# A change to a kernel

A Trainium2 kernel in raw Bass. Each change is traced through the code before it is run; then its result is given, and at the end why.

## The inputs

From the reference program:

~~~python
kernel_name = 'mk_gnn_preln_d2_gnn_r8_3482e6'
~~~

The reference program's inputs, by name, type and shape:

~~~text
x: float32 [6250, 512]
src: int32 [100000]
dst: int32 [100000]
edge_attr_4: float32 [100000, 4]
edge_attr_8: float32 [100000, 8]
L0_gnn_Wk: float32 [512, 256]
L0_gnn_bk: float32 [256]
L0_gnn_Wq: float32 [512, 256]
L0_gnn_bq: float32 [256]
L0_gnn_Wv: float32 [512, 256]
L0_gnn_bv: float32 [256]
L0_gnn_Wa: float32 [256, 512]
L0_gnn_ba: float32 [512]
L0_gnn_Wf: float32 [512, 512]
L0_gnn_bf: float32 [512]
L1_gnn_W_up0: float32 [128, 128]
L1_gnn_W_up1: float32 [128, 128]
L1_gnn_W_mlp1: float32 [8, 64]
L1_gnn_W_mlp2: float32 [64, 64]
L1_gnn_W_mlp3: float32 [64, 64]
L1_gnn_W_mlp4: float32 [64, 512]
L1_gnn_W_out0: float32 [256, 128]
L1_gnn_W_out1: float32 [256, 128]
~~~

## The kernel

This version passes the check below. Parts that the changes do not touch are left out, as marked.

~~~python
from contextlib import ExitStack
import concourse.bass as bass
from concourse import mybir
ALU = mybir.AluOpType
ACT = mybir.ActivationFunctionType
AX = mybir.AxisListType
F32 = mybir.dt.float32
F32R = mybir.dt.float32r
BF16 = mybir.dt.bfloat16
I32 = mybir.dt.int32
P = 128
D = 512
# ... lines 13 to 15 left out
MUL = 128
HID = 64
RB = 8
MW = 8 * MUL
U = 4
# ... lines 21 to 25 left out
SILU_2MOM = 1.679177
# ... lines 27 to 31 left out
def after(eng, sem, value):
    if not isinstance(value, int) or value > 0:
        eng.wait_ge(sem, value)
def held(eng, passed):
    eng.sem_inc(passed, 1)
def software_pipeline(eng, tiles, unroll, stages):
    rounds = tiles // unroll
    assert rounds > -(-max(lag for lag, _ in stages) // unroll)
    start = 1 + -(-max(lag for lag, _ in stages) // unroll)
    for t in range(start * unroll):
        for lag, stage in stages:
            if t >= lag:
                stage((t - lag) // unroll, (t - lag) % unroll)
    with eng.Fori(start, rounds) as i:
        for j in range(unroll):
            for lag, stage in stages:
                back = (j - lag) // unroll
                stage(i + back if back else i, (j - lag) % unroll)
    for t in range(rounds * unroll, tiles + max(lag for lag, _ in stages)):
        for lag, stage in stages:
            if t - lag < tiles:
                stage((t - lag) // unroll, (t - lag) % unroll)
def straight_pipeline(count, stages):
    for step in range(count + max(lag for lag, _ in stages)):
        for lag, stage in stages:
            if 0 <= step - lag < count:
                stage(step - lag)
# ... lines 59 to 64 left out
class Space:
    def __init__(self, nc, ctx, prefix):
        self.nc, self.ctx, self.prefix = nc, ctx, prefix
    def sb(self, name, shape, dt=F32):
        return self.ctx.enter_context(self.nc.sbuf_tensor(self.prefix + name, shape, dt))
    def ps(self, name, shape):
        return self.ctx.enter_context(self.nc.psum_tensor(self.prefix + name, shape, F32))
    def sem(self, name):
        return self.ctx.enter_context(self.nc.semaphore(self.prefix + name))
    def cleared_sem(self, name):
        return self.nc.alloc_semaphore(name=self.prefix + name)
def build_setup(nc, w, dram, n_rows, groups):
    half_groups = groups // 2
    with ExitStack() as ctx:
# ... lines 79 to 88 left out
        offset = s.sb("offset", [half_groups, 2, U])
# ... lines 90 to 92 left out
        spans = s.sb("spans", [1, groups * U], I32)
# ... lines 94 to 105 left out
        def _(sync):
# ... lines 107 to 121 left out
            for name, tile, ready in (("offset", offset_i, offset_i_ready), ("start", start, start_ready),
                                      ("span", span_i, span_ready)):
# ... lines 124 to 127 left out
            sync.dma_start(w["base"][:, :], dram["base"].to_broadcast([P, groups])).then_inc(base_in, 16)
            sync.dma_start(w["start"][:, :], dram["start"].to_broadcast([P, groups * U])).then_inc(base_in, 16)
# ... lines 130 to 132 left out
        def _(act):
# ... lines 134 to 138 left out
            for half in range(2):
                lo, hi = half * HID, (half + 1) * HID
                act.dma_start(mlp4[lo:hi, :], dram["L1_gnn_W_mlp4"]).then_inc(loaded, 16)
                act.dma_start(w["mlp1"][half * RB:(half + 1) * RB, lo:hi], dram["L1_gnn_W_mlp1"]).then_inc(loaded, 16)
                act.dma_start(w["mlp2"][lo:hi, lo:hi], dram["L1_gnn_W_mlp2"]).then_inc(loaded, 16)
                for copy in range(2):
                    act.dma_start(w["mlp3"][lo:hi, half, copy * HID:(copy + 1) * HID], dram["L1_gnn_W_mlp3"]).then_inc(loaded, 16)
            act.wait_ge(loaded, 16 * N_LOADED)
        @block.gpsimd
        def _(pool):
            pool.memset(w["mlp1"][:, :], 0.0).then_inc(cleared, 1)
            pool.memset(w["mlp2"][:, :], 0.0).then_inc(cleared, 1)
            pool.memset(w["mlp3"][:, :, :], 0.0).then_inc(cleared, 1)
# ... lines 152 to 162 left out
        def _(dve):
# ... lines 164 to 173 left out
            dve.tensor_tensor(from_base[:, :, :], least[:, :, :], group_base, ALU.subtract).then_inc(from_base_ready, 1)
            dve.wait_ge(from_base_ready, 1)
            dve.tensor_scalar(offset[:, :, :], from_base[:, :, :], float(P - SPAN), None, ALU.min).then_inc(offset_ready, 1)
# ... lines 177 to 180 left out
            dve.tensor_tensor(span_i[:, :, :], most[:, :, :], start[:, :, :], ALU.subtract).then_inc(span_ready, 1)
# ... lines 182 to 193 left out
            dve.tensor_tensor(w["wqkv_lo"][:, :, :], wqkv[:, :, :], w["wqkv_hi"][:, :, :].bitcast(F32), ALU.subtract)
            dve.tensor_tensor(w["mlp4_lo"][:, :], mlp4[:, :], w["mlp4_hi"][:, :].bitcast(F32), ALU.subtract)
            k = (SILU_2MOM / HID ** 0.5) / (2 * MUL) ** 0.5 / 10.0
            for c, factor in enumerate((k, k / 3.0 ** 0.5, k, k)):
                dve.tensor_scalar(w["wout"][:, c, :], wout[:, c, :], factor, None, ALU.mult)
def build_order(nc, w, dram, n_rows, n_edges):
    columns = n_edges // P
    groups = n_edges // (U * P)
    half_groups = groups // 2
    buckets = n_rows // BUCKET
    with ExitStack() as ctx:
# ... lines 205 to 226 left out
        spans = s.sb("spans", [1, groups], I32)
        widest = s.sb("widest", [1, 1])
        both = s.sb("both", [1, 1])
        ps_total = s.ps("ps_total", [P, buckets])
        ps_later = s.ps("ps_later", [P, buckets])
# ... lines 232 to 237 left out
        def _(sync):
# ... lines 239 to 246 left out
            sync.dma_start(w["src_base"][:, :], dram["src_base"].to_broadcast([P, groups])).then_inc(base_in, 16)
# ... lines 248 to 267 left out
        def _(dve):
# ... lines 269 to 274 left out
            for n in range(buckets):
                after(dve, counted, n - 1)
                dve.tensor_scalar(member[:, n % 2, :], bucket[:, :], float(n), None, ALU.is_equal, ALU.add,
# ... lines 278 to 283 left out
            dve.tensor_tensor(begin[:, :], upto[:, :], total[:, :], ALU.subtract).then_inc(begun, 1)
# ... lines 285 to 295 left out
            dve.tensor_tensor(span[:, :], of_edge[:, :, 1], of_edge[:, :, 0], ALU.subtract).then_inc(located, 1)
            dve.tensor_scalar(base[:, :], of_edge[:, :, 0], float(BUCKET), float(w["last_base"]), ALU.mult,
# ... lines 298 to 302 left out
            for n in range(buckets):
                after(dve, placed, n - 1)
                dve.tensor_scalar(member[:, n % 2, :], bucket[:, :], float(n), None, ALU.is_equal).then_inc(member_ready, 1)
# ... lines 306 to 314 left out
            dve.wait_ge(widest_ready, 1)
            dve.tensor_scalar(both[:, :], widest[:, :], float(SPAN // 2), w["widest"][:, 0:1], ALU.mult,
                              ALU.max).then_inc(widest_ready, 1)
            dve.wait_ge(widest_ready, 2)
            dve.tensor_scalar(w["wide"][:, :], both[:, :], float(SPAN), None, ALU.is_ge)
# ... lines 320 to 325 stand in the diff
        h = s.sb("h", [P, 2, D])
        hT_hi = s.sb("hT_hi", [P, 2, D], F32R)
        hT_lo = s.sb("hT_lo", [P, 2, D], F32R)
        q_out = s.sb("q_out", [P, 2, HD])
        kv_out = s.sb("kv_out", [P, 2, 2 * HD])
        stats = s.sb("stats", [P, 2, 6])
        mv = s.sb("mv", [P, 2, 2])
# ... lines 333 to 341 stand in the diff
        zeroed = s.sem("zeroed")
        (stats_ready, mv_ready, std_ready, rstd_ready, shift_ready, h_ready, xh_ready, turned, hi_ready, lo_ready,
         multiplied, q_ready, kv_ready) = (s.sem(n) for n in (
             "stats_ready", "mv_ready", "std_ready", "rstd_ready", "shift_ready", "h_ready", "xh_ready", "turned",
             "hi_ready", "lo_ready", "multiplied", "q_ready", "kv_ready"))
        dve_passed = s.sem("dve_passed")
        sorted_out = [s.sem(f"sorted_out{n}") for n in range(8)]
        block = ctx.enter_context(nc.Block())
        @block.sync
        def _(sync):
            def load(i, n):
                t, j = 4 * i + n, n % 2
                after(sync, xh_ready, t - 3)
# ... lines 355 to 359 left out
                sync.dma_start(dram["msg_rows_t"][t, :, :], w["zeros"][:, :]).then_inc(zeroed, 16)
            def store(i, n):
                t, j = 4 * i + n, n % 2
                after(sync, q_ready, t + 1)
                sync.dma_start(dram["q_tab_t"][t, :, :], q_out[:, j, :]).then_inc(out_q[j], 16)
# ... lines 365 to 370 stand in the diff
                sync.wait_ge(out_kv[j], 16 * tiles // 2)
        @block.vector
        def _(dve):
            def moments(i, n):
                t, j = 4 * i + n, n % 2
# ... lines 376 to 390 left out
            def subtract_high(i, n):
                t, j = 4 * i + n, n % 2
                dve.wait_ge(hi_ready, t + 1)
                after(dve, multiplied, t - 1)
                dve.tensor_tensor(hT_lo[:, j, :], ps_t[j][:, :], hT_hi[:, j, :].bitcast(F32),
                                  ALU.subtract).then_inc(lo_ready, 1)
            def add_bias(i, n):
                t, j = 4 * i + n, n % 2
                dve.wait_ge(multiplied, t + 1)
                after(dve, out_q[j], 16 * (2 * i + n // 2))
                dve.tensor_tensor(q_out[:, j, :], ps_q[j][:, :], w["bqkv"][:, 0:HD], ALU.add).then_inc(q_ready, 1)
                after(dve, out_kv[j], 16 * (2 * i + n // 2))
                dve.tensor_tensor(kv_out[:, j, :], ps_kv[j][:, :], w["bqkv"][:, HD:3 * HD],
                                  ALU.add).then_inc(kv_ready, 1)
            def add_residual(i, n):
                t, j = 4 * i + n, n % 2
# ... lines 407 to 412 stand in the diff
                t, j = 4 * i + n, n % 2
                act.wait_ge(mv_ready, t + 1)
                after(act, rstd_ready, t - 1)
                act.activation(std[:, j, :], mv[:, j, 1:2], ACT.Sqrt, bias=w["eps"][:, :]).then_inc(std_ready, 1)
            def normalise(i, n):
# ... lines 418 to 420 left out
                after(act, xh_ready, t - 1)
                act.activation(h[:, j, :], x[:, n, :], ACT.Relu, bias=shift[:, j, :],
                               scale=rstd[:, j, :]).then_inc(h_ready, 1)
            def copy_turned(i, n):
                t, j = 4 * i + n, n % 2
                act.wait_ge(turned, t + 1)
# ... lines 427 to 432 stand in the diff
                after(pool, sorted_out[t % 8], 16 * (t // 8))
                pool.indirect_dma_start(dram["record"], bass.IndirectOffsetOnAxis(ap=w["spot"][:, t:t + 1], axis=0),
                                        w["record"][:, t, :], None).then_inc(sorted_out[t % 8], 16)
            for n in range(8):
                pool.wait_ge(sorted_out[n], 16 * (columns // 8))
        @block.tensor
        def _(pe):
            def turn(i, n):
                t, j = 4 * i + n, n % 2
                pe.wait_ge(h_ready, t + 1)
                after(pe, lo_ready, t - 1)
                for c in range(D // P):
                    last = pe.transpose(ps_t[j][:, c * P:(c + 1) * P], h[:, j, c * P:(c + 1) * P], w["ident"][:, :])
                last.then_inc(turned, 1)
            def multiply(i, n):
                t, j = 4 * i + n, n % 2
                pe.wait_ge(lo_ready, t + 1)
                after(pe, q_ready, t - 1)
                after(pe, kv_ready, t - 1)
                for out, lo, hi in ((ps_q[j], 0, HD), (ps_kv[j], HD, 3 * HD)):
                    for c in range(D // P):
                        high, low = (part[:, j, c * P:(c + 1) * P] for part in (hT_hi, hT_lo))
                        w_high, w_low = (w[part][:, c, lo:hi] for part in ("wqkv_hi", "wqkv_lo"))
                        pe.matmul(out[:, :], high, w_high, start=(c == 0), stop=False)
                        pe.matmul(out[:, :], high, w_low, start=False, stop=False)
# ... lines 458 to 463 stand in the diff
    G2 = 2 * U
    with ExitStack() as ctx:
        s = Space(nc, ctx, "at_")
        recv = s.sb("recv", [P, 2, U], I32)
# ... lines 468 to 488 left out
        ps_q = s.ps("ps_q", [P, 2, U, HD])
        ps_b = s.ps("ps_b", [P, U, D])
# ... lines 491 to 493 left out
        gathered = [s.sem(f"gathered{n}") for n in range(3)]
        record_in = [s.sem(f"record_in{n}") for n in range(4)]
        idx_in = record_in[0:2]
        window_in = [s.sem(f"window_in{n}") for n in range(3)]
        scattered = [s.sem(f"scattered{r}") for r in range(NREP)]
        (place_ready, same_ready, turned, near_t_ready, spread, prod_ready, score_ready, earlier_ready, rank_ready,
         first_ready, row_f_ready, row_ready, exp_ready, msg_ready, summed, sums_ready, passed) = (s.sem(n) for n in (
             "place_ready", "same_ready", "turned", "near_t_ready", "spread", "prod_ready", "score_ready",
             "earlier_ready", "rank_ready", "first_ready", "row_f_ready", "row_ready", "exp_ready",
             "msg_ready", "summed", "sums_ready", "passed"))
        block = ctx.enter_context(nc.Block())
        def scatters_done(eng, i, slot):
# ... lines 506 to 508 left out
            eng.wait_ge(scattered[r], 16 * ((G2 // NREP) * i + slot // NREP + 1))
        def sync_program(sync, windowed):
# ... lines 511 to 535 left out
            if windowed:
                straight_pipeline(groups, [(0, load_records), (1, load_window)])
            else:
                software_pipeline(sync, tiles, G2, [(0, load)])
        def pool_program(pool, windowed):
# ... lines 541 to 551 left out
            def scatter(i, slot):
                b, u = slot // U, slot % U
                r = slot % NREP
                k = G2 * i + slot
                pool.wait_ge(sums_ready, k + 1)
                after(pool, scattered[r], 16 * ((G2 // NREP) * i + slot // NREP))
# ... lines 558 to 573 left out
            if windowed:
                straight_pipeline(groups, [(0, gather_sorted), (2, add_window)])
                pool.wait_ge(scattered[0], 16 * groups)
            else:
                software_pipeline(pool, tiles, G2, [(0, gather), (10, scatter)])
                for r in range(NREP):
                    pool.wait_ge(scattered[r], 16 * tiles // NREP)
        def vector_program(dve, windowed):
            def attend(i, slot):
# ... lines 583 to 587 left out
                after(dve, summed, U * (g - 1))
# ... lines 589 to 591 left out
                dve.tensor_scalar(off[:, :], recv[:, b, :], w["spare_f"][:, 0:1], None, ALU.subtract).then_inc(place_ready, 1)
# ... lines 593 to 614 left out
                for u in range(U):
                    last = dve.tensor_tensor(
# ... lines 617 to 619 left out
                last.then_inc(msg_ready, 1)
            def find_near(g):
                dve.wait_ge(record_in[g % 4], 16 * (g // 4 + 1))
                after(dve, same_ready, g)
                dve.tensor_scalar(place[:, :], record[:, g % 4, :, 0], w["src_base"][:, g:g + 1], None,
                                  ALU.subtract).then_inc(place_ready, 1)
                dve.wait_ge(place_ready, g + 1)
                after(dve, summed, g - 2)
# ... lines 628 to 639 left out
            def weigh_values(g):
                b = g % 2
                dve.wait_ge(exp_ready, g + 1)
                after(dve, summed, g - 1)
# ... lines 644 to 646 left out
            if windowed:
                straight_pipeline(groups, [(1, score_edges), (0, find_near), (1, weigh_values)])
            else:
                software_pipeline(dve, tiles, G2, [(U, attend)])
        def scalar_program(act, windowed):
            def exponentials(i, slot):
# ... lines 653 to 657 left out
                after(act, summed, U * (g - 1))
                act.activation(m[:, b, :, HD:AW], score[:, b, :].rearrange("p (u h) -> p u h", h=H),
                               ACT.Exp, scale=float(DK) ** -0.5).then_inc(exp_ready, 1)
            def copy_sums(i, slot):
                b, u = slot // U, slot % U
                k = G2 * i + slot
                act.wait_ge(summed, k + 1)
# ... lines 665 to 670 left out
            def window_exponentials(g):
                act.wait_ge(score_ready, g + 1)
                after(act, summed, g - 1)
                act.activation(m[:, g % 2, :, HD:AW], score[:, g % 2, :].rearrange("p (u h) -> p u h", h=H),
                               ACT.Exp, scale=float(DK) ** -0.5).then_inc(exp_ready, 1)
            def copy_window(g):
                act.wait_ge(summed, g + 1)
                after(act, scattered[0], 16 * (g - 1))
                act.copy(sums[:, g % 2, 0, :], ps_window[g % 2]).then_inc(sums_ready, 1)
            if windowed:
                straight_pipeline(groups, [(1, window_exponentials), (2, copy_window), (0, copy_turned)])
            else:
                software_pipeline(act, tiles, G2, [(U, exponentials), (G2, copy_sums)])
        def tensor_program(pe, windowed):
            def add_up(i, slot):
                b, u = slot // U, slot % U
                g = 2 * i + b
                k = G2 * i + slot
# ... lines 689 to 692 left out
                pe.matmul(ps_sum[u], same[:, b, u, :], m[:, b, u, :], start=True, stop=True).then_inc(summed, 1)
            def turn_near(g):
                pe.wait_ge(same_ready, g + 1)
                after(pe, near_t_ready, g - 1)
                for u in range(U):
                    last = pe.transpose(ps_turned[g % 2][:, u * P:(u + 1) * P], near[:, g % 3, u, :], w["ident"][:, :])
                last.then_inc(turned, 1)
# ... lines 700 to 706 left out
            def add_window(g):
                pe.wait_ge(msg_ready, g + 1)
                after(pe, sums_ready, g - 1)
                for u in range(U):
                    last = pe.matmul(ps_window[g % 2], near[:, g % 3, u, :], m[:, g % 2, u, :],
                                     start=(u == 0), stop=(u == U - 1))
                last.then_inc(summed, 1)
            if windowed:
                straight_pipeline(groups, [(2, add_window), (1, spread_queries), (0, turn_near)])
            else:
                software_pipeline(pe, tiles, G2, [(G2, add_up)])
# ... lines 718 to 732 left out
def build_update(nc, w, dram, n_rows):
    tiles = n_rows // P
    with ExitStack() as ctx:
# ... lines 736 to 757 left out
        ps_a = s.ps("ps_a", [P, HD])
        ps_1 = [s.ps(f"ps_1{j}", [P, 4 * P]) for j in range(2)]
        ps_2 = [s.ps(f"ps_2{j}", [P, D]) for j in range(2)]
        ps_h = s.ps("ps_h", [P, D])
        ps_s = [s.ps(f"ps_s{j}", [P, D]) for j in range(2)]
        part_in = [s.sem(f"part_in{j}") for j in range(2)]
        out_s = [s.sem(f"out_s{j}") for j in range(2)]
        names = ("tot_ready", "empty_ready", "den_ready", "rden_ready", "a_ready", "a_turned", "aT_ready", "multiplied1",
                 "r1T_ready", "hi_ready", "lo_ready", "wf_split", "multiplied2", "dense_ready", "x2_ready", "stats_ready", "mv_ready", "std_ready",
                 "rstd_ready", "shift_ready", "h_ready", "h_turned", "hT_ready", "multiplied3", "s_ready")
        (tot_ready, empty_ready, den_ready, rden_ready, a_ready, a_turned, aT_ready, multiplied1, r1T_ready,
         hi_ready, lo_ready, wf_split, multiplied2, dense_ready, x2_ready, stats_ready, mv_ready, std_ready, rstd_ready, shift_ready, h_ready,
         h_turned, hT_ready, multiplied3, s_ready) = (s.sem(n) for n in names)
        dve_passed = s.sem("dve_passed")
        block = ctx.enter_context(nc.Block())
        @block.sync
        def _(sync):
# ... lines 775 to 783 left out
            software_pipeline(sync, tiles, 2, [(0, load), (12, store)])
# ... lines 785 to 787 left out
        def _(dve):
            dve.tensor_copy(wf_hi[:, :, :], w["wf"][:, :, :]).then_inc(wf_split, 1)
            dve.wait_ge(wf_split, 1)
            dve.tensor_tensor(wf_lo[:, :, :], w["wf"][:, :, :], wf_hi[:, :, :].bitcast(F32), ALU.subtract).then_inc(wf_split, 1)
            def subtract_high(i, j):
# ... lines 793 to 795 left out
                dve.tensor_tensor(r1T_lo[:, j, :, :], r1T[:, j, :, :], r1T_hi[:, j, :, :].bitcast(F32),
                                  ALU.subtract).then_inc(lo_ready, 1)
# ... lines 798 to 836 left out
            def copy_turned(i, j):
# ... lines 838 to 840 left out
                dve.tensor_copy(hT[:, j, :], ps_h[:, :]).then_inc(hT_ready, 1)
            software_pipeline(dve, tiles, 2, [(9, copy_turned), (6, scales), (0, normalise_sums), (3, subtract_high), (5, add_residual)])
        @block.scalar
        def _(act):
# ... lines 845 to 849 left out
            def relu1(i, j):
                t = 2 * i + j
                act.wait_ge(multiplied1, t + 1)
                after(act, lo_ready, t - 1)
# ... lines 854 to 866 left out
            def normalise(i, j):
# ... lines 868 to 870 left out
                act.activation(h[:, j, 0, :], w["xh"][:, t, 0:MUL], ACT.Relu, bias=shift[:, j, :],
                               scale=rstd[:, j, :]).then_inc(h_ready, 1)
                act.activation(h[:, j, 1:4, :], w["xh"][:, t, MUL:D].rearrange("p (u m) -> p m u", m=3), ACT.Relu,
                               bias=shift[:, j, :], scale=rstd[:, j, :]).then_inc(h_ready, 1)
            def copy_s(i, j):
# ... lines 876 to 878 left out
                act.mul(s_out[:, j, :], ps_s[j][:, :], float(MUL) ** -0.5).then_inc(s_ready, 1)
            software_pipeline(act, tiles, 2, [(6, deviation), (1, copy_aT), (3, round_r1T), (2, relu1), (11, copy_s), (7, normalise)])
        @block.tensor
        def _(pe):
            pe.wait_ge(wf_split, 2)
            def turn_a(i, j):
# ... lines 885 to 887 left out
                for c in range(2):
                    last = pe.transpose(ps_a[:, c * P:(c + 1) * P], a[:, j, c * P:(c + 1) * P], w["ident"][:, :])
                last.then_inc(a_turned, 1)
            def layer1(i, j):
                t = 2 * i + j
                pe.wait_ge(aT_ready, t + 1)
                after(pe, r1T_ready, 4 * (t - 1))
                for o in range(4):
                    for c in range(2):
                        last = pe.matmul(ps_1[j][:, o * P:(o + 1) * P], w["wa"][:, c, o * P:(o + 1) * P], aT[:, j, c, :],
                                         start=(c == 0), stop=(c == 1))
                last.then_inc(multiplied1, 1)
            def layer2(i, j):
                t = 2 * i + j
                pe.wait_ge(lo_ready, t + 1)
                after(pe, dense_ready, t - 1)
                for c in range(4):
                    pe.matmul(ps_2[j][:, :], r1T_hi[:, j, c, :], wf_hi[:, c, :], start=(c == 0), stop=False)
                    pe.matmul(ps_2[j][:, :], r1T_hi[:, j, c, :], wf_lo[:, c, :], start=False, stop=False)
                    last = pe.matmul(ps_2[j][:, :], r1T_lo[:, j, c, :], wf_hi[:, c, :], start=False, stop=(c == 3))
                last.then_inc(multiplied2, 1)
            def turn_h(i, j):
# ... lines 910 to 912 left out
                for c in range(4):
                    last = pe.transpose(ps_h[:, c * P:(c + 1) * P], h[:, j, c, :], w["ident"][:, :])
                last.then_inc(h_turned, 1)
            def up(i, j):
# ... lines 917 to 919 left out
                for c in range(4):
                    last = pe.matmul(ps_s[j][:, c * P:(c + 1) * P], hT[:, j, c * P:(c + 1) * P],
                                     w["wup"][:, min(c, 1), :], start=True, stop=True)
                last.then_inc(multiplied3, 1)
            software_pipeline(pe, tiles, 2, [(1, turn_a), (2, layer1), (4, layer2), (10, up), (8, turn_h)])
def build_messages(nc, w, dram, n_edges):
    tiles = n_edges // P
    G2 = 2 * U
    with ExitStack() as ctx:
        s = Space(nc, ctx, "ms_")
        send = s.sb("send", [P, 2, U], I32)
# ... lines 931 to 940 stand in the diff
        to_y = s.sb("to_y", [P, 2, U, 4, P])
        place = s.sb("place", [P, 2, U])
        near = s.sb("near", [P, 2, U, PAD + SPAN])
        near_y = s.sb("near_y", [P, 2, U, 4 * (PAD + SPAN) + PAD])
        earlier = s.sb("earlier", [P, U, P])
# ... lines 946 to 948 left out
        row_f = s.sb("row_f", [P, U])
        row = [s.sb(f"row{n}", [P, 1], I32) for n in range(G2)]
        dot1 = s.sb("dot1", [P, 2, MUL])
        dot2 = s.sb("dot2", [P, MUL])
# ... lines 953 to 971 stand in the diff
            return near_y[:, b, :, PAD:].rearrange("p u (m c) -> p u m c", m=4)[:, :, :, 0:SPAN]
        def sync_program(sync, windowed):
            def load(i, slot):
                if slot % U:
# ... lines 976 to 984 stand in the diff
                    after(sync, row_f_ready, g - 1)
                held(sync, passed)
                after(sync, to_y_ready, g - 1)
                held(sync, passed)
# ... lines 989 to 998 left out
            software_pipeline(sync, tiles, G2, [(0, load)])
        def indices_in(eng, i, b, windowed):
            eng.wait_ge(idx_in[b], (48 if windowed else 64) * (i + 1))
        def pool_program(pool, windowed):
            def gather(i, slot):
                b, u = slot // U, slot % U
                k = G2 * i + slot
                if u == 0:
                    indices_in(pool, i, b, windowed)
                after(pool, prods_ready, k - G2 + 1)
# ... lines 1009 to 1011 left out
            def add_to_rows(i, slot):
                k = G2 * i + slot
# ... lines 1014 to 1029 left out
            if windowed:
                software_pipeline(pool, tiles, G2, [(0, gather), (G2, add_to_window)])
                pool.wait_ge(scattered, 16 * tiles // U)
            else:
                software_pipeline(pool, tiles, G2, [(0, gather), (7, add_to_rows)])
                pool.wait_ge(scattered, 16 * tiles)
        def vector_program(dve, windowed):
            def receivers(i, slot):
# ... lines 1038 to 1042 left out
                dve.tensor_tensor(place[:, b, :], recv[:, b, :], w["start"][:, bass.ds(g * U, U)],
                                  ALU.subtract).then_inc(place_ready, 1)
                dve.wait_ge(place_ready, g + 1)
                after(dve, summed, U * (g - 1))
# ... lines 1047 to 1051 left out
            def shared_receivers(i, slot):
# ... lines 1053 to 1057 left out
                after(dve, summed, U * (g - 1))
# ... lines 1059 to 1068 left out
                dve.tensor_scalar(off[:, :], recv[:, b, :], w["spare_f"][:, 0:1], None, ALU.subtract).then_inc(off_ready, 1)
                dve.wait_ge(rank_ready, g + 1)
                dve.tensor_scalar(first[:, :], rank[:, :], 0.0, None, ALU.is_equal).then_inc(first_ready, 1)
                dve.wait_ge(first_ready, g + 1)
                dve.wait_ge(off_ready, g + 1)
                dve.tensor_tensor(row_f[:, :], first[:, :], off[:, :], ALU.mult).then_inc(row_f_ready, 1)
                dve.wait_ge(row_f_ready, g + 1)
                for u in range(U):
# ... lines 1077 to 1090 stand in the diff
                dve.wait_ge(gathered[slot], 16 * (i + 1))
                dve.wait_ge(dot1_ready, k + 1)
                after(dve, dot_ready, k)
                dve.scalar_tensor_tensor(out=dot2[:, :], in0=node[:, slot, 2, :], scalar=y[:, b, u, 2:3], in1=dot1[:, j, :],
                                         op0=ALU.mult, op1=ALU.add).then_inc(dot2_ready, 1)
# ... lines 1096 to 1099 left out
            def products(i, slot):
                j = slot % 2
                k = G2 * i + slot
                dve.wait_ge(weighed, k + 1)
                after(dve, summed, k - 1)
# ... lines 1105 to 1108 left out
                                  node[:, slot, 1:4, :], ALU.mult)
                dve.wait_ge(dot_ready, k + 1)
                dve.tensor_tensor(prods[:, j, 5, :], wts[:, 3, :], dot[:, j, :], ALU.mult).then_inc(prods_ready, 1)
            if windowed:
                dve.memset(near[:, :, :, :].rearrange("p b u c -> p (b u c)"), 0.0).then_inc(padded, 1)
# ... lines 1114 to 1140 stand in the diff
                if u == 0:
                    indices_in(act, i, b, windowed)
                act.wait_ge(gathered[slot], 16 * (i + 1))
                after(act, dot2_ready, k - 1)
                act.activation(dot1[:, j, :], node[:, slot, 1, :], ACT.Copy, scale=y[:, b, u, 1:2]).then_inc(dot1_ready, 1)
            def copy_group(i, slot):
# ... lines 1147 to 1150 left out
                act.wait_ge(summed, U * (g + 1))
                after(act, scattered, 16 * (g - 1))
                for half in range(2):
                    act.copy(sums[:, b, :].rearrange("p (n k) -> p k n", k=8)[:, half * 4:(half + 1) * 4, :],
                             ps_m[b][:, half * D:(half + 1) * D].rearrange("p (k n) -> p k n", k=4)).then_inc(sums_ready, 1)
            def copy_tile(i, slot):
                k = G2 * i + slot
                act.wait_ge(summed, k + 1)
                after(act, scattered, 16 * (k - 1))
                for half in range(2):
# ... lines 1161 to 1194 stand in the diff
                pe.matmul(ps_w[slot % 2][:, :], parts, w["mlp4_lo"][:, :],
                          start=False, stop=True).then_inc(weighed, 1)
            def add_up(i, slot):
                b, u, j = slot // U, slot % U, slot % 2
                g = 2 * i + b
                k = G2 * i + slot
                if u == 0:
# ... lines 1202 to 1209 left out
                pe.matmul(ps_m[j][:, 7 * MUL:8 * MUL], to[:, b, u, :], prods[:, j, 5, :],
                          start=True, stop=True).then_inc(summed, 1)
            def add_up_window(i, slot):
                b, u, j = slot // U, slot % U, slot % 2
                g = 2 * i + b
                k = G2 * i + slot
                if u == 0:
                    after(pe, sums_ready, 2 * (g - 1))
                    for half in range(2):
                        pe.matmul(ps_m[b][:, half * D:(half + 1) * D], w["zero"][:, 0:P], w["zero"][:, :],
# ... lines 1220 to 1226 left out
                for block_of_row in range(3):
                    add(block_of_row * P, block_of_row, near_y[:, b, u, PAD:2 * PAD + SPAN])
                add(3 * P - PAD, 3, near_y[:, b, u, 0:PAD + SPAN])
                pe.matmul(ps_m[b][:, 4 * P:7 * P].rearrange("p (k n) -> p k n", k=3)[:, :, bass.ds(offset, SPAN)],
                          prods[:, j, 4, :], planes(b)[:, u, 1:4, :], start=False, stop=(u == U - 1),
# ... lines 1232 to 1238 stand in the diff
        @block.gpsimd
        def _(pool):
            by_path(pool, w["wide"], pool_program)
        @block.vector
        def _(dve):
# ... lines 1244 to 1250 left out
def build_output(nc, w, dram, n_rows):
    tiles = n_rows // P
    TERMS = [((0, 0), (7, 1)), ((4, 2), (1, 3)), ((5, 2), (2, 3)), ((6, 2), (3, 3))]
    with ExitStack() as ctx:
# ... lines 1255 to 1258 left out
        ps_t = [s.ps(f"ps_t{n}", [P, D]) for n in range(4)]
        ps_o = [s.ps(f"ps_o{n}", [P, D]) for n in range(4)]
        tot_in = [s.sem(f"tot_in{n}") for n in range(4)]
        stored = [s.sem(f"stored{j}") for j in range(2)]
        turned, totT_ready, multiplied, out_ready = (s.sem(n) for n in (
            "turned", "totT_ready", "multiplied", "out_ready"))
        block = ctx.enter_context(nc.Block())
        def sync_program(sync, windowed):
            def load(i, n):
                t = 4 * i + n
                if windowed:
                    after(sync, multiplied, t - 3)
# ... lines 1271 to 1278 left out
            software_pipeline(sync, tiles, 4, [(0, load), (4, store)])
            for j in range(2):
                sync.wait_ge(stored[j], 16 * tiles // 2)
        def vector_program(dve, windowed):
            def add_residual(i, n):
                t = 4 * i + n
                dve.wait_ge(multiplied, t + 1)
# ... lines 1286 to 1291 left out
            software_pipeline(dve, tiles, 4, [(0, add_residual)])
        def scalar_program(act, windowed):
            def copy_turned(i, n):
                t = 4 * i + n
                for half in range(2):
                    act.wait_ge(turned, 2 * t + half + 1)
                    after(act, multiplied, t - 1)
                    act.copy(totT[:, n % 2, half * D:(half + 1) * D], ps_t[2 * (n % 2) + half][:, :]).then_inc(totT_ready, 1)
            if not windowed:
                software_pipeline(act, tiles, 4, [(0, copy_turned)])
        def tensor_program(pe, windowed):
            def turn(i, n):
# ... lines 1304 to 1306 left out
                for half in range(2):
                    for c in range(4):
                        last = pe.transpose(ps_t[2 * (n % 2) + half][:, c * P:(c + 1) * P],
                                            tot[:, n, half * D + c * P:half * D + (c + 1) * P], w["ident"][:, :])
                    last.then_inc(turned, 1)
            def multiply(i, n):
# ... lines 1313 to 1320 left out
                for o, terms in enumerate(TERMS):
                    for a, (block_of_row, weight) in enumerate(terms):
                        last = pe.matmul(ps_o[n][:, o * MUL:(o + 1) * MUL], by_block[:, block_of_row, :],
                                         w["wout"][:, weight, :], start=(a == 0), stop=(a == 1))
                last.then_inc(multiplied, 1)
            software_pipeline(pe, tiles, 4, [(0, multiply)] if windowed else [(0, turn), (1, multiply)])
# ... lines 1327 to 1338 left out
def build(nc, dram, n_rows, n_edges):
    groups = n_edges // (U * P)
    def scratch(name, shape, dt=F32):
        return nc.dram_tensor(name, shape, dt, kind="Internal").ap()
    dram["q_tab"] = scratch("q_tab", (n_rows, HD))
    dram["kv_tab"] = scratch("kv_tab", (n_rows, 2 * HD))
    dram["s_tab"] = scratch("s_tab", (n_rows, D))
    dram["att_sum"] = [scratch(f"att_sum{r}", (n_rows, AW)) for r in range(NREP)]
    msg_sum = scratch("msg_sum", (n_rows * MW,))
    dram["msg_rows"] = msg_sum.rearrange("(n k) -> n k", k=MW)
    dram["msg_cols"] = msg_sum.rearrange("(c k) -> c k", c=P)
    dram["base"] = scratch("base", (1, groups), I32)
# ... lines 1351 to 1356 stand in the diff
    dram["span"] = scratch("span", (1, groups * U), I32)
    by_tile = "(t p) n -> t p n"
    for name in ("q_tab", "kv_tab", "s_tab", "msg_rows", "out"):
        dram[name + "_t"] = dram[name].rearrange(by_tile, p=P)
    dram["att_sum_t"] = [table.rearrange(by_tile, p=P) for table in dram["att_sum"]]
    with ExitStack() as ctx:
        s = Space(nc, ctx, "w_")
        w = {
            "xh": s.sb("xh", [P, n_rows // P, D]),
            "mlp1": s.sb("mlp1", [2 * RB, P]),
            "mlp2": s.sb("mlp2", [P, P]),
            "mlp3": s.sb("mlp3", [P, 2, P]),
# ... lines 1369 to 1372 left out
            "before": s.sb("before", [P, P]),
            "iota_f": s.sb("iota_f", [P, P]),
            "spare_f": s.sb("spare_f", [P, 1]),
            "base": s.sb("base", [P, groups], I32),
            "start": s.sb("start", [P, groups * U]),
            "offset": s.sb("offset", [1, groups * U], I32),
            "zero": s.sb("zero", [P, 4 * MUL], BF16),
            "src_base": s.sb("src_base", [P, groups], I32),
# ... lines 1381 to 1384 left out
        with ExitStack() as first_layer:
# ... lines 1386 to 1394 left out
            with ExitStack() as projection:
                s = Space(nc, projection, "w_")
                w |= {
# ... lines 1398 to 1401 left out
                    "record": s.sb("record", [P, n_edges // P, 2], I32),
                    "spot": s.sb("spot", [P, n_edges // P], I32),
                }
                with nc.cleanup_on_exit():
                    build_setup(nc, w, dram, n_rows, groups)
                    build_order(nc, w, dram, n_rows, n_edges)
                build_project(nc, w, dram, n_rows, n_edges)
            build_attention(nc, w, dram, n_edges)
            build_update(nc, w, dram, n_rows)
        build_messages(nc, w, dram, n_edges)
# ... lines 1412 to 1415 left out
def layout(inputs):
# ... lines 1417 to 1420 left out
    n_rows, n_edges = node_rows(n), edge_rows(e)
    groups = n_edges // (U * P)
# ... lines 1423 to 1426 left out
    for name, a in (("src", src), ("dst", dst)):
        full = np.full(n_edges, n, a.dtype)
        full[:e] = a
        arrays[name + "_row"] = full.reshape(groups, 1, U * P)
        arrays[name + "_col"] = np.ascontiguousarray(full.reshape(groups, U, P).transpose(0, 2, 1))
    y = np.asarray(inputs["edge_attr_4"])
    full = np.zeros((n_edges, 4), y.dtype)
    full[:e] = y
    arrays["y"] = np.ascontiguousarray(full.reshape(groups, U, P, 4).transpose(0, 2, 1, 3)).reshape(groups, P, U * 4)
    radial = np.asarray(inputs["edge_attr_8"])
    full = np.zeros((n_edges, RB), radial.dtype)
    full[:e] = radial
    arrays["radial"] = np.ascontiguousarray(
        full.reshape(groups, 2, 2 * P, RB).transpose(0, 1, 3, 2)).reshape(groups, 2 * RB, 2 * P)
    return arrays, n_rows, n_edges
def kernel(**inputs):
# ... lines 1443 to 1445 left out
    arrays, n_rows, n_edges = layout(inputs)
    nc = bacc.Bacc("TRN2", target_bir_lowering=False, num_devices=1)
    dram, by_name = {}, {}
    for name, a in arrays.items():
        by_name[f"in_{name}"] = a
        dram[name] = nc.dram_tensor(f"in_{name}", a.shape, mybir.dt.from_np(a.dtype), kind="ExternalInput").ap()
    dram["out"] = nc.dram_tensor("out", (n_rows, D), F32, kind="ExternalOutput").ap()
    build(nc, dram, n_rows, n_edges)
    result = run_bass_kernel_spmd(nc, [by_name], core_ids=[0])
    return result.results[0]["out"][:np.asarray(inputs["x"]).shape[0]]
~~~

## The check

Each version is built for the chip and then run in the instruction-level simulator with its race detector on. The run must end, and the outputs must be finite and agree with the reference within bounds. A version can fail by a data race, a semaphore race, a deadlock, NaN or inf, wrong values, a read of memory that it has not written, or a refusal by the build. The simulator fills memory that was never written with NaN and refuses most reads of bytes that still belong to an earlier tile. The race detector takes semaphore waits and drains, with what follows from them, as order. Queue order serves between TensorE's matmuls and transposes, except in the row-tile case below; on another engine it does not order a compute instruction's write after an earlier compute instruction's read, whatever the distance. It also counts as data races, when nothing orders them, two engines on one PSUM bank and 32-partition quadrant, reads included; two matmuls from different row tiles of one tiling mode into one bank and quadrant; and two Pool instructions in which different Q7 cores both read or both write the same 16 partitions, the cores being counted from each operand's start partition. A wait on an engine's compute instruction covers its earlier compute instructions. Most reads of SBUF or PSUM bytes last written under another tensor's name are refused, padding included.

## Change 1, to the kernel above

~~~diff
--- before.py
+++ after.py
@@ -320,6 +320,7 @@
 def build_project(nc, w, dram, n_rows, n_edges):
     tiles = n_rows // P
     columns = n_edges // P
+    groups = n_edges // (U * P)
     with ExitStack() as ctx:
         s = Space(nc, ctx, "pj_")
         x = s.sb("x", [P, 4, D])
@@ -333,9 +334,20 @@
         std = s.sb("std", [P, 2, 1])
         rstd = s.sb("rstd", [P, 2, 1])
         shift = s.sb("shift", [P, 2, 1])
+        radial = s.sb("radial", [2 * RB, 4, 2 * P])
+        h3 = x[:, 0:2, :]
+        h1 = x[:, 2, :].rearrange("p (b e) -> p b e", b=2)
+        h2 = x[:, 3, :].rearrange("p (b e) -> p b e", b=2)
+        parts = [hT_hi[:, 0, :], hT_hi[:, 1, :], hT_lo[:, 0, :], hT_lo[:, 1, :]]
         ps_t = [s.ps(f"ps_t{j}", [P, D]) for j in range(2)]
         ps_q = [s.ps(f"ps_q{j}", [P, HD]) for j in range(2)]
         ps_kv = [s.ps(f"ps_kv{j}", [P, 2 * HD]) for j in range(2)]
+        ps_hidden = [ps_t[0][:, n * 2 * P:(n + 1) * 2 * P] for n in range(2)]
+        ps_last = ps_kv
+        radial_in = [s.sem(f"radial_in{n}") for n in range(4)]
+        parts_out = [s.sem(f"parts_out{n}") for n in range(4)]
+        (hidden1, hidden2, hidden3, h1_ready, h2_ready, h3_ready, parts_ready) = (s.sem(n) for n in (
+            "hidden1", "hidden2", "hidden3", "h1_ready", "h2_ready", "h3_ready", "parts_ready"))
         x_in = [s.sem(f"x_in{n}") for n in range(4)]
         out_q = [s.sem(f"out_q{j}") for j in range(2)]
         out_kv = [s.sem(f"out_kv{j}") for j in range(2)]
@@ -365,6 +377,17 @@
                 after(sync, kv_ready, t + 1)
                 sync.dma_start(dram["kv_tab_t"][t, :, :], kv_out[:, j, :]).then_inc(out_kv[j], 16)
             software_pipeline(sync, tiles, 4, [(0, load), (0, clear), (7, store)])
+            def load_radial(g):
+                n = g % 4
+                after(sync, hidden1, g - 3)
+                sync.dma_start(radial[:, n, :], dram["radial"][g, :, :]).then_inc(radial_in[n], 16)
+            def store_parts(g):
+                n = g % 4
+                sync.wait_ge(parts_ready, g + 1)
+                sync.dma_start(dram["parts"][g, :, :], parts[n]).then_inc(parts_out[n], 16)
+            straight_pipeline(groups, [(0, load_radial), (3, store_parts)])
+            for n in range(4):
+                sync.wait_ge(parts_out[n], 16 * len(range(n, groups, 4)))
             sync.wait_ge(zeroed, 16 * (NREP + 1) * tiles)
             for j in range(2):
                 sync.wait_ge(out_q[j], 16 * tiles // 2)
@@ -407,6 +430,11 @@
                 dve.wait_ge(h_ready, t + 1)
                 dve.tensor_tensor(w["xh"][:, t, :], x[:, n, :], h[:, j, :], ALU.add).then_inc(xh_ready, 1)
             software_pipeline(dve, tiles, 4, [(1, scales), (3, add_residual), (4, subtract_high), (6, add_bias), (0, moments)])
+            def split_h3(g):
+                dve.wait_ge(h3_ready, g + 1)
+                dve.tensor_tensor(parts[g % 4][HID:P, :], h3[HID:P, g % 2, :], parts[g % 4][HID:P, :].bitcast(F32),
+                                  ALU.subtract).then_inc(parts_ready, 1)
+            straight_pipeline(groups, [(0, split_h3)])
         @block.scalar
         def _(act):
             def deviation(i, n):
@@ -427,6 +455,26 @@
                 after(act, multiplied, t - 1)
                 act.copy(hT_hi[:, j, :], ps_t[j][:, :]).then_inc(hi_ready, 1)
             software_pipeline(act, tiles, 4, [(1, deviation), (4, copy_turned), (2, normalise)])
+            def silu1(g):
+                act.wait_ge(hidden1, g + 1)
+                after(act, hidden2, g - 1)
+                act.activation(h1[:, g % 2, :], ps_hidden[0], ACT.Silu, scale=float(RB) ** -0.5).then_inc(h1_ready, 1)
+            def silu2(g):
+                act.wait_ge(hidden2, g + 1)
+                after(act, hidden3, g - 1)
+                act.activation(h2[:, g % 2, :], ps_hidden[1], ACT.Silu,
+                               scale=SILU_2MOM * float(HID) ** -0.5).then_inc(h2_ready, 1)
+            def silu3(g):
+                act.wait_ge(hidden3, g + 1)
+                if g >= 4:
+                    act.wait_ge(parts_out[g % 4], 16 * (g // 4))
+                act.activation(parts[g % 4], ps_last[g % 2][:, :], ACT.Silu, scale=SILU_2MOM * float(HID) ** -0.5)
+                after(act, parts_ready, g - 1)
+                act.activation(h3[HID:P, g % 2, :], ps_last[g % 2][HID:P, :], ACT.Silu,
+                               scale=SILU_2MOM * float(HID) ** -0.5).then_inc(h3_ready, 1)
+            act.wait_ge(xh_ready, tiles)
+            act.wait_ge(multiplied, tiles)
+            straight_pipeline(groups, [(2, silu3), (1, silu2), (0, silu1)])
         @block.gpsimd
         def _(pool):
             for t in range(columns):
@@ -458,6 +506,24 @@
                         last = pe.matmul(out[:, :], low, w_high, start=False, stop=(c == D // P - 1))
                 last.then_inc(multiplied, 1)
             software_pipeline(pe, tiles, 4, [(5, multiply), (3, turn)])
+            def layer1(g):
+                pe.wait_ge(radial_in[g % 4], 16 * (g // 4 + 1))
+                after(pe, h1_ready, g)
+                pe.matmul(ps_hidden[0], w["mlp1"][:, :], radial[:, g % 4, :], start=True, stop=True).then_inc(hidden1, 1)
+            def layer2(g):
+                pe.wait_ge(h1_ready, g + 1)
+                after(pe, h2_ready, g)
+                pe.matmul(ps_hidden[1], w["mlp2"][:, :], h1[:, g % 2, :], start=True, stop=True).then_inc(hidden2, 1)
+            def layer3(g):
+                pe.wait_ge(h2_ready, g + 1)
+                after(pe, h3_ready, g - 1)
+                for half in range(2):
+                    last = pe.matmul(ps_last[g % 2][:, half * 2 * P:(half + 1) * 2 * P], w["mlp3"][:, half, :], h2[:, g % 2, :],
+                                     start=True, stop=True)
+                last.then_inc(hidden3, 1)
+            pe.wait_ge(lo_ready, tiles)
+            pe.wait_ge(kv_ready, tiles)
+            straight_pipeline(groups, [(2, layer3), (1, layer2), (0, layer1)])
 def build_attention(nc, w, dram, n_edges):
     tiles = n_edges // P
     groups = tiles // U
@@ -931,10 +997,6 @@
         recv = s.sb("recv", [P, 2, U], I32)
         recv_row = s.sb("recv_row", [P, 2, U, P], I32)
         y = s.sb("y", [P, 2, U, 4])
-        radial = s.sb("radial", [2 * RB, 2, 2 * P])
-        h1 = s.sb("h1", [P, 2 * P])
-        h2 = s.sb("h2", [P, 2 * P])
-        h3 = s.sb("h3", [P, 2, U * P])
         h3_parts = s.sb("h3_parts", [P, 2, U * P], F32R)
         node = s.sb("node", [P, G2, 4, MUL])
         to = s.sb("to", [P, 2, U, P])
@@ -953,19 +1015,18 @@
         dot = s.sb("dot", [P, 2, MUL])
         prods = s.sb("prods", [P, 2, 6, MUL])
         sums = s.sb("sums", [P, 2, MW])
-        ps_h = [s.ps(f"ps_h{n}", [P, U * P]) for n in range(2)]
         ps_w = [s.ps(f"ps_w{n}", [P, 4 * MUL]) for n in range(2)]
         ps_m = [s.ps(f"ps_m{n}", [P, MW]) for n in range(2)]
         idx_in = [s.sem(f"idx_in{b}") for b in range(2)]
-        mlp_in = [s.sem(f"mlp_in{b}") for b in range(2)]
+        parts_in = [s.sem(f"parts_in{b}") for b in range(2)]
         gathered = [s.sem(f"gathered{n}") for n in range(G2)]
         names = ("scattered", "place_ready", "to_ready", "earlier_ready", "rank_ready", "first_ready", "off_ready",
                  "row_f_ready", "row_ready", "to_y_ready", "dot1_ready", "dot2_ready", "dot_ready", "prods_ready",
-                 "hidden", "h1_ready", "h2_ready", "h3_ready", "parts_ready", "weighed", "summed",
+                 "weighed", "summed",
                  "sums_ready", "passed", "padded")
         (scattered, place_ready, to_ready, earlier_ready, rank_ready, first_ready, off_ready,
          row_f_ready, row_ready, to_y_ready, dot1_ready, dot2_ready, dot_ready, prods_ready,
-         hidden, h1_ready, h2_ready, h3_ready, parts_ready, weighed, summed,
+         weighed, summed,
          sums_ready, passed, padded) = (s.sem(n) for n in names)
         block = ctx.enter_context(nc.Block())
         def planes(b):
@@ -976,9 +1037,9 @@
                     return
                 b = slot // U
                 g = 2 * i + b
-                after(sync, hidden, 4 * (g - 1))
+                after(sync, weighed, U * (g - 1))
                 held(sync, passed)
-                sync.dma_start(radial[:, b, :], dram["radial"][g, :, :]).then_inc(mlp_in[b], 16)
+                sync.dma_start(h3_parts[:, b, :], dram["parts"][g, :, :]).then_inc(parts_in[b], 16)
                 if windowed:
                     after(sync, place_ready, g - 1)
                 else:
@@ -1077,14 +1138,6 @@
                     after(dve, scattered, 16 * (U * (g - 2) + u + 1))
                     dve.tensor_scalar(row[U * b + u][:, :], row_f[:, u:u + 1], w["spare_f"][:, 0:1], None,
                                       ALU.add).then_inc(row_ready, 1)
-            def split_h3(i, slot):
-                if slot % U:
-                    return
-                b = slot // U
-                g = 2 * i + b
-                dve.wait_ge(h3_ready, g + 1)
-                dve.tensor_tensor(h3_parts[HID:P, b, :], h3[HID:P, b, :], h3_parts[HID:P, b, :].bitcast(F32),
-                                  ALU.subtract).then_inc(parts_ready, 1)
             def dots(i, slot):
                 b, u, j = slot // U, slot % U, slot % 2
                 k = G2 * i + slot
@@ -1114,27 +1167,8 @@
                 dve.memset(near_y[:, :, :, :].rearrange("p b u c -> p (b u c)"), 0.0).then_inc(padded, 1)
                 dve.wait_ge(padded, 2)
             receivers_stage = receivers if windowed else shared_receivers
-            software_pipeline(dve, tiles, G2, [(3, receivers_stage), (4, split_h3), (5, dots), (6, products)])
+            software_pipeline(dve, tiles, G2, [(3, receivers_stage), (5, dots), (6, products)])
         def scalar_program(act, windowed):
-            def silu(i, slot):
-                layer, b = (0, 1, None, 2)[slot % U], slot // U
-                g = 2 * i + b
-                if layer is None:
-                    return
-                n = 3 * b + layer
-                act.wait_ge(hidden, 4 * g + (layer + 1 if layer < 2 else 4))
-                if layer == 0:
-                    act.activation(h1[:, :], ps_h[n % 2][:, 0:2 * P], ACT.Silu, scale=float(RB) ** -0.5).then_inc(h1_ready, 1)
-                elif layer == 1:
-                    act.activation(h2[:, :], ps_h[n % 2][:, 0:2 * P], ACT.Silu,
-                                   scale=SILU_2MOM * float(HID) ** -0.5).then_inc(h2_ready, 1)
-                else:
-                    after(act, weighed, U * (g - 1))
-                    act.activation(h3_parts[:, b, :], ps_h[n % 2][:, :], ACT.Silu,
-                                   scale=SILU_2MOM * float(HID) ** -0.5)
-                    after(act, parts_ready, g - 1)
-                    act.activation(h3[HID:P, b, :], ps_h[n % 2][HID:P, :], ACT.Silu,
-                                   scale=SILU_2MOM * float(HID) ** -0.5).then_inc(h3_ready, 1)
             def first_dot(i, slot):
                 b, u, j = slot // U, slot % U, slot % 2
                 k = G2 * i + slot
@@ -1161,34 +1195,16 @@
                     act.copy(sums[:, slot % 2, half * D:(half + 1) * D],
                              ps_m[slot % 2][:, half * D:(half + 1) * D]).then_inc(sums_ready, 1)
             if windowed:
-                software_pipeline(act, tiles, G2, [(0, silu), (4, first_dot), (7, copy_group)])
+                software_pipeline(act, tiles, G2, [(4, first_dot), (7, copy_group)])
             else:
-                software_pipeline(act, tiles, G2, [(0, silu), (4, first_dot), (7, copy_tile)])
+                software_pipeline(act, tiles, G2, [(4, first_dot), (7, copy_tile)])
         def tensor_program(pe, windowed):
-            def mlp(i, slot):
-                layer, b = (0, 1, 2, 2)[slot % U], slot // U
-                half = slot % U - 2
-                g = 2 * i + b
-                n = 3 * b + layer
-                if layer == 0:
-                    pe.wait_ge(mlp_in[b], 16 * (i + 1))
-                    after(pe, h2_ready, g)
-                    pe.matmul(ps_h[n % 2][:, 0:2 * P], w["mlp1"][:, :], radial[:, b, :],
-                              start=True, stop=True).then_inc(hidden, 1)
-                elif layer == 1:
-                    pe.wait_ge(h1_ready, g + 1)
-                    after(pe, h3_ready, g)
-                    pe.matmul(ps_h[n % 2][:, 0:2 * P], w["mlp2"][:, :], h1[:, :], start=True, stop=True).then_inc(hidden, 1)
-                else:
-                    pe.wait_ge(h2_ready, g + 1)
-                    pe.matmul(ps_h[n % 2][:, half * 2 * P:(half + 1) * 2 * P], w["mlp3"][:, half, :], h2[:, :],
-                              start=True, stop=True).then_inc(hidden, 1)
             def weigh(i, slot):
                 b, u = slot // U, slot % U
                 g = 2 * i + b
                 k = G2 * i + slot
                 if u == 0:
-                    pe.wait_ge(parts_ready, g + 1)
+                    pe.wait_ge(parts_in[b], 16 * (i + 1))
                 after(pe, prods_ready, k - 1)
                 parts = h3_parts[:, b, u * P:(u + 1) * P]
                 pe.matmul(ps_w[slot % 2][:, :], parts, w["mlp4_hi"][:, :], start=True, stop=False)
@@ -1232,7 +1248,7 @@
                           skip_group_check=True)
                 add(7 * P - PAD, 5, near[:, b, u, :]).then_inc(summed, 1)
             add_up_stage = add_up_window if windowed else add_up
-            software_pipeline(pe, tiles, G2, [(0, mlp), (6, weigh), (7, add_up_stage)])
+            software_pipeline(pe, tiles, G2, [(6, weigh), (7, add_up_stage)])
         @block.sync
         def _(sync):
             by_path(sync, w["wide"], sync_program)
@@ -1351,6 +1367,7 @@
     dram["src_base"] = scratch("src_base", (1, groups), I32)
     dram["src_span"] = scratch("src_span", (1, groups), I32)
     dram["record"] = scratch("record", (n_edges, 2), I32)
+    dram["parts"] = scratch("parts", (groups, P, U * P), F32R)
     dram["record_g"] = dram["record"].rearrange("(g p u) k -> g p (u k)", p=P, u=U)
     dram["offset"] = scratch("offset", (1, groups * U), I32)
     dram["start"] = scratch("start", (1, groups * U))
~~~

### Trace

1. The diff, hunk by hunk.
 - `build_project` gains `groups`.
 - It gains an SBUF tile `radial` [16, 4, 256]. Views `h3`, `h1`, `h2` are laid over `x`, and `parts` over `hT_hi`/`hT_lo`. `ps_hidden` is two 256-column views of `ps_t[0]`; `ps_last = ps_kv`. Fifteen semaphores are added.
 - Sync: `load_radial`, `store_parts`, and waits on `parts_out`.
 - DVE: `split_h3`. ACT: `silu1`, `silu2`, `silu3` after waits on `xh_ready` and `multiplied`. PE: `layer1`, `layer2`, `layer3` after waits on `lo_ready` and `kv_ready`.
 - `build_messages` loses `radial`, `h1`, `h2`, `h3`, `ps_h` and the MLP stages and semaphores. It loads `h3_parts` from `dram["parts"]` under `parts_in`.
 - `build` adds DRAM `parts` (groups, P, 512) in F32R.

2. Are the operands legal? `x[:, 2, :]` holds 512 floats and splits into 2 × 256, matching the `[P, 2P]` output of each hidden layer. `parts[n]` is [128, 512] F32R and the DRAM rows are F32R, so the Sync DMA makes no cast. `hT_hi` was already written by `act.copy` and read by DVE through `.bitcast(F32)`, the form `split_h3` uses. Two DVE tensor inputs start at partition 64 in both `h3` and `parts`, the same quadrant. `ps_last[g % 2]` is `[P, 2 * HD]`; with `parts` 512 wide, HD must be 256, and the defining line is left out. SBUF grows by 4 KiB per partition; the total cannot be formed from the printed lines.

3. Do the views over `x` start too early? ACT waits `xh_ready >= tiles`. `add_residual` is the last reader of `x` for a tile, and it waits `h_ready`, so ACT's own `normalise` reads and the loads behind them are finished. The first `h1` write follows. Closed.

4. Do `parts` overwrite live `hT` data? ACT waits `multiplied >= tiles`; `multiply` waits `lo_ready`, which carries DVE's last read of `hT_hi`, and itself reads both tiles. No reader remains when `silu3(0)` writes `parts[0]`.

5. Ring of four for `parts`. At g=0, `silu3` writes all 128 partitions, then `h3[64:128, 0]`, raising `h3_ready` to 1. `split_h3(0)` waits 1; that wait covers the earlier ACT write of `parts[0]`. `store_parts(0)` waits `parts_ready >= 1`, which covers both writers. At g=4 ACT waits `parts_out[0] >= 16`, the increment of g=0. At g=8 it waits 32. The last stores are waited by `16 * len(range(n, groups, 4))`. `h3` has two slots: g=2 waits `parts_ready >= 1`, covering the reader of slot 0. Each `parts_out` semaphore has at most one DMA in flight at its wait, since g=4 cannot store before ACT passed 16.

6. Ring for `radial`. `load_radial(4)` waits `hidden1 >= 1`, so `layer1(0)` has read slot 0. `layer1(4)` waits `radial_in[0] >= 32`. Good.

7. SBUF hidden tiles. `silu1(2)` rewrites `h1` slot 0 after `hidden2 >= 1`, meaning `layer2(0)` read it. `silu2(2)` rewrites `h2` slot 0 after `hidden3 >= 1`. Both hold.

8. `ps_last`. `layer3(2)` writes `ps_kv[0]` after `h3_ready >= 1`; that increment is on the second activation of `silu3(0)`, after both reads. `layer3(0)` follows `kv_ready >= tiles`. For g=1 the other tensor is used, with its own bank at 2 KiB each. DVE does not read PSUM in `split_h3`.

9. `ps_hidden`. `ps_t[0]` is [P, 512] fp32, 2048 bytes per partition, exactly one bank. `ps_hidden[0]` is columns 0–255 and `ps_hidden[1]` columns 256–511, so both halves sit in one bank. Each matmul has 128 output partitions, touching all four quadrants. The Trainium skill's PSUM page says that a TensorE write and a ScalarE read on the same bank and quadrant collide even at disjoint columns. Is every PE write to one half ordered against the ACT read of the other?
 PE order: step 0 `layer1(0)`; step 1 `layer2(0)`, `layer1(1)`; step 2 `layer3(0)`, `layer2(1)`, `layer1(2)`.
 ACT order: step 0 `silu1(0)`; step 1 `silu2(0)`, `silu1(1)`; step 2 `silu3(0)`, `silu2(1)`, `silu1(2)`.

10. Step 1 by hand. `layer2(0)` waits `h1_ready >= 1`, writes columns 256–511 and raises `hidden2` to 1. That releases `silu2(0)`: `act.wait_ge(hidden2, g + 1)`, whose `after(act, hidden3, -1)` is empty; it reads columns 256–511. `layer1(1)` waits `radial_in[1] >= 16` and `after(pe, h1_ready, 1)`, already met by `silu1(0)`, and writes columns 0–255. Nothing in `layer1(1)` waits `h2_ready`, and nothing in `silu2(0)` waits `hidden1 >= 2`. Could the radial DMA order it? `load_radial(1)` waits `hidden1 >= -2`, which is no wait. The write and the read are unordered both ways.

11. A middle trip, g=5. `layer1(5)` waits `h1_ready >= 5`, that is `silu1(4)`, which ACT issues after `silu2(3)`. So the read of `silu2(3)` is covered, but `silu2(4)` needs only `hidden2 >= 5` from `layer2(4)`, the matmul directly before `layer1(5)` on PE. `layer3(3)` between them in neither queue adds order. At the last group `layer1(groups-1)` meets `silu2(groups-2)` likewise. The other direction, `layer2(g)` against `silu1(g)`, is closed by `h1_ready >= g + 1`, and `silu1(g+1)` waits `hidden1 >= g + 2`, issued after `layer2(g)`.
 The removed PE code had `after(pe, h2_ready, g)` on its first layer; the new one asks only for `h1_ready`.

12. Is bit clearing a further fault? Both halves use `start=True, stop=True` with no accumulation, so cleared bits lose no sum. Values would survive in a simulator that ignored collisions.

13. Messages side. `h3_parts[:, b, :]` is loaded after `weighed >= U * (g - 1)`: for g=2, four increments, all reads of g=0. `weigh` waits `parts_in[b] >= 16 * (i + 1)`. DRAM `parts` was fully stored before Sync left `build_project`. No stuck wait appears: the removed `hidden`, `h3_ready` and `parts_ready` have no remaining printed users. All stages in the new straight pipelines wait on earlier work, so no cycle forms.

14. Weighing. The build accepts the printed operands, apart from an unseen space total. The first fault is met in `build_project`: `layer1(1)` writing the bank of `ps_t[0]` while `silu2(0)` reads it, unordered on every schedule and repeated each group. The forecast is a PSUM bank race.

Verdict before the run: it fails with a data race (chance of passing: 4 in 100).

### Result

The version was refused by the build.

~~~text
ValueError: only gpsimd can initiate dmas that cast (dtypes that differ, or float32r to float32r), but attempted to cast in_=AP(tensor=SBTensorHandle(name='pj_hT_hi', shape=VecI64([128, 2, 512]), dtype=dt.float32r, base_partition=0, manual_sbuf_range=None, manual_base_name=None, donated_from=None), offset=0, ap=[[1024, 128], [1, 512]], const_val=None, runtime_checks=(), dep_tracking_offset=None) to out=AP(tensor=DRamTensorHandle(name='parts', shape=VecI64([196, 128, 512]), dtype=dt.float32r, base_partition=0, manual_sbuf_range=None, manual_base_name=None, donated_from=None), offset=0, ap=[[512, 128], [1, 512]], const_val=None, runtime_checks=(), dep_tracking_offset=None)
  line 362, in build_project: @block.sync
  line 388, in _: straight_pipeline(groups, [(0, load_radial), (3, store_parts)])
  line 58, in straight_pipeline: stage(step - lag)
  line 387, in store_parts: sync.dma_start(dram["parts"][g, :, :], parts[n]).then_inc(parts_out[n], 16)
~~~

## Trying a fix

The message refuses `store_parts`: a Sync DMA from `pj_hT_hi` (float32r) to DRAM `parts` (float32r, 196 groups). A float32r source is read as float32, so a float32r destination is a cast, which only GpSimd may issue; step 2 took equal dtypes for a plain copy. Change 1 set it off by giving `parts` F32R. The load into `h3_parts` makes the same slip. A repair must move the already rounded bits as F32 on both sides; bitcasts at the two printed DMAs do so and keep both on Sync with their semaphores. The refusal also hides the race of steps 9 to 11: both `ps_hidden` halves share the bank of `ps_t[0]`. Taking the second from `ps_t[1]`, idle after `lo_ready >= tiles`, separates them.

~~~diff
--- before.py
+++ after.py
@@ -343,5 +343,5 @@
         ps_q = [s.ps(f"ps_q{j}", [P, HD]) for j in range(2)]
         ps_kv = [s.ps(f"ps_kv{j}", [P, 2 * HD]) for j in range(2)]
-        ps_hidden = [ps_t[0][:, n * 2 * P:(n + 1) * 2 * P] for n in range(2)]
+        ps_hidden = [ps_t[n][:, 0:2 * P] for n in range(2)]
         ps_last = ps_kv
         radial_in = [s.sem(f"radial_in{n}") for n in range(4)]
@@ -385,5 +385,5 @@
                 n = g % 4
                 sync.wait_ge(parts_ready, g + 1)
-                sync.dma_start(dram["parts"][g, :, :], parts[n]).then_inc(parts_out[n], 16)
+                sync.dma_start(dram["parts"][g, :, :], parts[n].bitcast(F32)).then_inc(parts_out[n], 16)
             straight_pipeline(groups, [(0, load_radial), (3, store_parts)])
             for n in range(4):
@@ -1040,5 +1040,5 @@
                 after(sync, weighed, U * (g - 1))
                 held(sync, passed)
-                sync.dma_start(h3_parts[:, b, :], dram["parts"][g, :, :]).then_inc(parts_in[b], 16)
+                sync.dma_start(h3_parts[:, b, :].bitcast(F32), dram["parts"][g, :, :]).then_inc(parts_in[b], 16)
                 if windowed:
                     after(sync, place_ready, g - 1)
@@ -1368,5 +1368,5 @@
     dram["src_span"] = scratch("src_span", (1, groups), I32)
     dram["record"] = scratch("record", (n_edges, 2), I32)
-    dram["parts"] = scratch("parts", (groups, P, U * P), F32R)
+    dram["parts"] = scratch("parts", (groups, P, U * P))
     dram["record_g"] = dram["record"].rearrange("(g p u) k -> g p (u k)", p=P, u=U)
     dram["offset"] = scratch("offset", (1, groups * U), I32)
~~~

Both DMAs become float32 to float32, and the bits that ACT and DVE rounded arrive unchanged. `layer1` and `silu1` use the bank of `ps_t[0]`, `layer2` and `silu2` that of `ps_t[1]`, each pair closed by its own semaphores. No tile is added. The remaining risks are a build that wants the float32r operand of `weigh` written as float32r, and the unseen SBUF total with 4 KiB of `radial`. The first weighs most. Chance of passing: 70 in 100.

The patched version passed the check.

The run confirms that the build accepts both DMAs and that the outputs agree; the patched version was not run on a chip. It cures the fault for the check, keeps the whole change and adds no wait. The `ps_hidden` hunk was not tested alone, so no run shows the race. "A repair must move the already rounded bits as F32" is too strong: by the message's rule, GpSimd could issue these DMAs too.

## Why change 1 failed

The rule is in the message and on the Trainium skill's DMA page: a float32r destination always casts, whatever the source, and casting during a DMA is left to SWDGE, which is GpSimd's path. Before change 1, the printed writers of `hT_hi`, `hT_lo` and `h3_parts` were ACT and DVE instructions. No printed DMA touched these tiles, so the rule had nothing to refuse.

On a chip. The build refuses this version, so no program exists and nothing reaches a chip.

The trace in hindsight. Step 2 went wrong: "`parts[n]` is [128, 512] F32R and the DRAM rows are F32R, so the Sync DMA makes no cast." Equal dtypes were taken to mean no cast, without checking the DMA page's float32r clause. The printed `F32R` in `dram["parts"] = scratch(...)`, in `hT_hi`, and the issuer `sync` were enough. Step 13 passed the second such DMA, into `h3_parts`, looking at semaphores and store order only, and step 14 repeated that the printed operands are accepted.

Steps 9 to 11 found an ordering gap that the build never reached. It holds by the printed waits, but no run shows it; the patched version removes it with two banks. Step 11's sentence about `layer3(3)` is garbled: on PE, `layer3(3)` is issued just before `layer2(4)`, not between it and `layer1(5)`; its point, that `layer3(3)` adds no order, holds. Step 14 ranked that race as the first fault because it kept step 2's false answer: the refusal of `store_parts` comes before any run.

To carry over. When a change stores or loads a float32r tile by a DMA from Sync or ACT, check the destination's dtype: a float32r destination counts as a cast, even from a float32r source, and only gpsimd may start it. On the other queues the destination must not be float32r; viewing both sides as F32, as the patch does, moves the bits without a cast.
